# Reordering of the scan's VectorE steps around the token-send steps, with new placement of the last norm pieces

A Trainium2 kernel in raw Bass, reviewed for correctness before it was run.

## The reference

~~~python
import numpy as np
import jax
import jax.numpy as jnp
def _softmax(x, axis=-1):
    return jax.nn.softmax(x, axis=axis)
def _gelu(x):
    return jax.nn.gelu(x, approximate=True)
def _silu(x):
    return jax.nn.silu(x)
def _sigmoid(x):
    return jax.nn.sigmoid(x)
def _layernorm(x, axis=-1, eps=1e-05):
    m = jnp.mean(x, axis=axis, keepdims=True)
    v = jnp.var(x, axis=axis, keepdims=True)
    return (x - m) / jnp.sqrt(v + eps)
def _scatter_add(tgt, idx, src, axis=0):
    return tgt.at[idx].add(src)
def _segment_sum(src, seg, n):
    return jax.ops.segment_sum(src, seg, n)
kernel_name = 'mk_recurrent_d1_jaxref_r4_19575c'
def setup_inputs(seed: int=0):
    np.random.seed(seed)
    _w = jnp.asarray
    def _L0_attn_setup():
        import jax, jax.numpy as jnp
        import numpy as np
        def soft_clamp(x, lo, hi, sharpness):
            c = (hi + lo) / 2.0
            r = (hi - lo) / 2.0
            xn = (x - c) / (r + 1e-08)
            return jnp.tanh(xn * sharpness) / sharpness * r + c
        key = jax.random.key(seed)
        ks = jax.random.split(key, 7)
        B, L, D, N = (2, 512, 256, 16)
        x = jax.random.normal(ks[0], (B, L, D), dtype=jnp.float32)
        Wdt = jax.random.normal(ks[1], (D, D), dtype=jnp.float32) * 0.02
        bdt = jnp.full((D,), -2.0, dtype=jnp.float32)
        WB = jax.random.normal(ks[2], (N, D), dtype=jnp.float32) * (1.0 / np.sqrt(D))
        WC = jax.random.normal(ks[3], (N, D), dtype=jnp.float32) * (1.0 / np.sqrt(D))
        A_log = jax.random.normal(ks[4], (D, N), dtype=jnp.float32) * 0.1
        Dp = jnp.full((D,), 0.1, dtype=jnp.float32)
        return {'x': x, 'Wdt': Wdt, 'bdt': bdt, 'WB': WB, 'WC': WC, 'A_log': A_log, 'Dp': Dp}
    _L0_attn_in = _L0_attn_setup()
    def _L0_ffn_setup():
        import jax, jax.numpy as jnp
        import numpy as np
        import math
        N_EXP = 8
        TOP_K = 2
        CAPACITY_FACTOR = 1.25
        def _capacity(num_tokens):
            cap = math.floor(TOP_K * CAPACITY_FACTOR * num_tokens / N_EXP)
            cap += cap % 2
            return int(cap)
        key = jax.random.key(seed)
        k1, k2, k3, k4 = jax.random.split(key, 4)
        B, C, d = (4, 256, 256)
        x = jax.random.normal(k1, (B, C, d), dtype=jnp.float32)
        w_g = jax.random.normal(k2, (d, N_EXP), dtype=jnp.float32) * 0.02
        c_fc = jax.random.normal(k3, (N_EXP, d, 4 * d), dtype=jnp.float32) * 0.02
        c_proj = jax.random.normal(k4, (N_EXP, 4 * d, d), dtype=jnp.float32) * 0.02
        return {'x': x, 'w_g': w_g, 'c_fc': c_fc, 'c_proj': c_proj}
    _L0_ffn_in = _L0_ffn_setup()
    _d = {'L0_attn_x': _L0_attn_in['x'], 'L0_attn_Wdt': _L0_attn_in['Wdt'], 'L0_attn_bdt': _L0_attn_in['bdt'], 'L0_attn_WB': _L0_attn_in['WB'], 'L0_attn_WC': _L0_attn_in['WC'], 'L0_attn_A_log': _L0_attn_in['A_log'], 'L0_attn_Dp': _L0_attn_in['Dp'], 'L0_ffn_w_g': _L0_ffn_in['w_g'], 'L0_ffn_c_fc': _L0_ffn_in['c_fc'], 'L0_ffn_c_proj': _L0_ffn_in['c_proj']}
    _x0 = _d['L0_attn_x']
    _d['L0_attn_x'] = jax.random.normal(jax.random.fold_in(jax.random.key(seed), 1), (4, 1024, 256), dtype=_x0.dtype)
    del _x0
    return _d
def reference(L0_attn_x, L0_attn_Wdt, L0_attn_bdt, L0_attn_WB, L0_attn_WC, L0_attn_A_log, L0_attn_Dp, L0_ffn_w_g, L0_ffn_c_fc, L0_ffn_c_proj):
    def _L0_attn_ref(x, Wdt, bdt, WB, WC, A_log, Dp):
        import jax, jax.numpy as jnp
        import numpy as np
        def soft_clamp(x, lo, hi, sharpness):
            c = (hi + lo) / 2.0
            r = (hi - lo) / 2.0
            xn = (x - c) / (r + 1e-08)
            return jnp.tanh(xn * sharpness) / sharpness * r + c
        dt = soft_clamp(jax.nn.softplus(x @ Wdt.T + bdt), 0.001, 0.1, 0.5)
        B_param = x @ WB.T
        C_param = x @ WC.T
        A = -jnp.exp(soft_clamp(A_log, -5.0, 5.0, 0.5))
        dt_A = soft_clamp(dt[..., None] * A[None, None], -8.0, 8.0, 0.5)
        dA = jnp.exp(dt_A)
        dB = dt[..., None] * B_param[:, :, None, :]
        dA_t = jnp.moveaxis(dA, 1, 0)
        dB_t = jnp.moveaxis(dB, 1, 0)
        x_t = jnp.moveaxis(x, 1, 0)
        C_t = jnp.moveaxis(C_param, 1, 0)
        h0 = jnp.zeros(x.shape[:1] + (x.shape[2], A.shape[1]), dtype=jnp.float32)
        def step(h, inp):
            dAt, dBt, xt, Ct = inp
            h = dAt * h + dBt * xt[..., None]
            h_norm = jnp.sqrt(jnp.sum(h * h, axis=(1, 2), keepdims=True))
            scale = jnp.minimum(20.0 / (h_norm + 1e-08), 1.0)
            h = h * scale
            y = jnp.einsum('bdn,bn->bd', h, Ct) + Dp * xt
            return (h, y)
        _, ys = jax.lax.scan(step, h0, (dA_t, dB_t, x_t, C_t))
        return jnp.moveaxis(ys, 0, 1)
    def _L0_ffn_ref(x, w_g, c_fc, c_proj):
        import jax, jax.numpy as jnp
        import numpy as np
        import math
        N_EXP = 8
        TOP_K = 2
        CAPACITY_FACTOR = 1.25
        def _capacity(num_tokens):
            cap = math.floor(TOP_K * CAPACITY_FACTOR * num_tokens / N_EXP)
            cap += cap % 2
            return int(cap)
        B, C, d = x.shape
        T = B * C
        cap = _capacity(T)
        xt = x.reshape(T, d)
        logits = xt @ w_g
        top_v, top_i = jax.lax.top_k(logits, TOP_K)
        full = jnp.full_like(logits, -jnp.inf)
        full = full.at[jnp.arange(T)[:, None], top_i].set(top_v)
        probs = jax.nn.softmax(full, axis=-1)
        exp_mask = jax.nn.one_hot(top_i, N_EXP, dtype=jnp.int32)
        exp_mask = jnp.transpose(exp_mask, (1, 0, 2))
        exp_rank = jnp.cumsum(exp_mask.reshape(TOP_K * T, N_EXP), axis=0) - 1
        exp_rank = exp_rank.reshape(TOP_K, T, N_EXP)
        exp_mask = exp_mask * (exp_rank < cap).astype(jnp.int32)
        exp_rank = jnp.sum(exp_mask * exp_rank, axis=-1)
        exp_weights = exp_mask.astype(x.dtype) * probs[None]
        rank_oh = jax.nn.one_hot(exp_rank, cap, dtype=x.dtype)
        cb_weight = jnp.einsum('kte,ktc->tec', exp_weights, rank_oh)
        sec_mask = (cb_weight != 0).astype(x.dtype)
        exp_batches = jnp.einsum('tec,td->ecd', sec_mask, xt)
        h = jax.nn.gelu(jnp.einsum('ecd,edf->ecf', exp_batches, c_fc), approximate=False)
        exp_out = jnp.einsum('ecf,efd->ecd', h, c_proj)
        out = cb_weight.reshape(T, N_EXP * cap) @ exp_out.reshape(N_EXP * cap, d)
        return out.reshape(B, C, d)
    x = L0_attn_x
    xn = _layernorm(x, axis=-1)
    s = _L0_attn_ref(xn, L0_attn_Wdt, L0_attn_bdt, L0_attn_WB, L0_attn_WC, L0_attn_A_log, L0_attn_Dp)
    g = _silu(_L0_ffn_ref(xn, L0_ffn_w_g, L0_ffn_c_fc, L0_ffn_c_proj))
    x = x + s * g
    return x
_drawn_inputs = setup_inputs
def setup_inputs(seed=0):
    import zlib
    import numpy as np
    out = dict(_drawn_inputs(seed))
    spreads = {'L0_attn_bdt': (-2.0, 0.6), 'L0_attn_Dp': (0.10000000149011612, 0.6)}
    factors = {'L0_attn_Wdt': 8.0, 'L0_attn_A_log': 8.0}
    for name, (base, spread) in spreads.items():
        noise = np.random.default_rng([zlib.crc32(name.encode()), seed]).standard_normal(out[name].shape)
        drawn = base * np.exp(spread * noise) if base else spread * noise
        out[name] = jnp.asarray(drawn.astype(out[name].dtype))
    for name, factor in factors.items():
        out[name] = (out[name] * factor).astype(out[name].dtype)
    return out
~~~

## The kernel before

This version passed the check below.

Parts that the change does not touch are left out, as marked.

~~~python
import math
from contextlib import ExitStack
import concourse.bass as bass
from concourse import mybir
NB, NT, D, NS = 4, 1024, 256, 16
NE, CAP, FF = 8, 1280, 1024
P = 128
DH = D // P
TOK = NB * NT
TILES = TOK // P
CH = NT // P
HALF = 64
NHALF = NT // HALF
BLK = 16
NBLK = NT // BLK
BPB = P // BLK
QUAD = 4
QPB = BLK // QUAD
RING = 2 * BLK
SLOTS = NE * CAP
TS = 256
TPE = CAP // TS
SC = SLOTS // P
EC = CAP // P
YPAD = 2 * BLK
FC = FF // P
CLAMP = 20.0
DT_LO, DT_HI, SHARP = 0.001, 0.1, 0.5
DT_C, DT_R = (DT_HI + DT_LO) / 2, (DT_HI - DT_LO) / 2
DT_K = DT_R / SHARP
Z_TOP = 2.0
HALVES = NT // HALF
WIN = 2 * QUAD - 1
NG = NB * DH
PREP_BANKS = (4, 5)
CONSTS = 17
PIECES = 16
CRING = 4 * HALF
def build(nc, x, wdtT, bdt, wb, wc, a_log, dpar, w_g, c_fc, c_proj, out):
    f32, bf16, i32 = mybir.dt.float32, mybir.dt.bfloat16, mybir.dt.int32
    ALU, ACT, AX = mybir.AluOpType, mybir.ActivationFunctionType, mybir.AxisListType
    ctx = ExitStack()
    span = lambda first, count: slice(first, first + count)
    with ctx:
        def sb(name, shape, dt=f32):
            return ctx.enter_context(nc.sbuf_tensor(name, shape, dt))
        def sem(name):
            return ctx.enter_context(nc.semaphore(name))
        xnd = nc.dram_tensor("xnd", (TOK, D), f32, kind="Internal").ap()
        xg = nc.dram_tensor("xg", (SLOTS + P, D), f32, kind="Internal").ap()
        yg = nc.dram_tensor("yg", (SLOTS + P, D), f32, kind="Internal").ap()
        xts = nc.dram_tensor("xts", (CH, P, DH, NB, P), f32, kind="Internal").ap()
        ys = nc.dram_tensor("ys", (NT + YPAD, NB, D), f32, kind="Internal").ap()
# ... lines 54 to 68 left out
        ARENA = 40816
# ... lines 70 to 75 left out
        SD = NB * DH * HALF
        tanhb = take(2 * P * HALF).rearrange("p (f s t) -> p f s t", f=2, t=HALF)
        stage = take(2 * 2 * SD).rearrange("p (f w s) -> p f w s", f=2, w=2)
        da = take(RING * P).rearrange("p (t d) -> p t d", d=P)
        ur = take(RING * P).rearrange("p (t d) -> p t d", d=P)
        hr_at = at[0]
        hr = take(RING * P).rearrange("p (t d) -> p t d", d=P)
        win = take(BLK * NG * WIN).rearrange("p (t c g) -> p t c g", g=NG, c=WIN)
        xt = take(DH * TS).rearrange("p (k s) -> p k s", k=DH)
# ... lines 85 to 89 left out
        xin = take(P)
        vv = take(P)
        junk = take(2 * P).rearrange("p (f d) -> p f d", f=2)
        horner = take(2)
        qv = horner[:, 1:2]
        ac = take(2)
        mx = take(1)
        sv = take(RING * 2).rearrange("p (t w) -> p t w", w=2)
        cs = take(2 * BLK * DH).rearrange("p (f t k) -> p f t k", f=2, k=DH)
        terms = take(RING * 4).rearrange("p (t w) -> p t w", w=4)
        prep_at = at[0]
        wdt_sb = take(DH * D).rearrange("p (k m) -> p k m", k=DH)
# ... lines 102 to 115 left out
        xnT = arena[:, 18432:26624].rearrange("p (i k b t) -> p i k b t", i=CH, k=DH, b=NB)
        at2 = [hr_at + RING * P + BLK * NG * WIN]
        def lay(n):
            at2[0] += n
            assert at2[0] <= hr_at + RING * P + BLK * NG * WIN + DH * TS + FC * TS + 2 * D, at2[0]
            return arena[:, at2[0] - n:at2[0]]
        wg_sb = lay(DH * 32).rearrange("p (k m) -> p k m", k=DH)
# ... lines 123 to 125 left out
        JT = TILES
# ... lines 127 to 146 left out
        homes = [(0, rows_of(wf.rearrange("p k f -> p (k f)"))), (8, rows_of(wp.rearrange("p k d -> p (k d)"))),
                 (16, rows_of(hid.rearrange("p k s -> p (k s)"))), (24, rows_of(xt.rearrange("p k s -> p (k s)"))),
                 (26, yrow), (28, xrow[:, :, :]), (30, rows_of(wf.rearrange("p k f -> p (k f)"))[:, 0:2])]
        home_of = lambda j: max(n for n, (first, _) in enumerate(homes) if first <= j)
        by_chunk = "p (i b d) -> p i b d"
        flat = lambda a: a.rearrange("p k d -> p (k d)")
# ... lines 153 to 160 left out
        ps = [ctx.enter_context(nc.psum_tensor(f"ps{i}", [P, 512], f32)) for i in range(8)]
# ... lines 162 to 209 left out
        T_ready = sem("T_ready")
        h_ready = sem("h_ready")
        q_ready = sem("q_ready")
        v_ready = sem("v_ready")
        m_ready = sem("m_ready")
        s_ready = sem("s_ready")
        ac_ready = sem("ac_ready")
        ta_ps = sem("ta_ps")
# ... lines 218 to 228 left out
        decay_ready = sem("decay_ready")
        y_out = sem("y_out")
        xrow_in = sem("xrow_in")
        xt_tp = sem("xt_tp")
        xt_in = sem("xt_in")
        mm1_ps = sem("mm1_ps")
        gelu_done = sem("gelu_done")
        mm2_ps = sem("mm2_ps")
        ye_sb = sem("ye_sb")
        ye_out = sem("ye_out")
        wf_in = sem("wf_in")
        wp_in = sem("wp_in")
        g_in = [sem(f"g_in{k}") for k in range(3)]
        x_in = [sem(f"x_in{k}") for k in range(CH)]
        y_in = [sem(f"y_in{k}") for k in range(CH)]
        dg_ready = sem("dg_ready")
        comb_ps = sem("comb_ps")
        silu_done = sem("silu_done")
        f_mul = sem("f_mul")
        o_ready = sem("o_ready")
        o_out = sem("o_out")
        xn_tok = x.rearrange("b (i p) d -> p b i d", p=P)
        ys_tok = ys[YPAD:].rearrange("(i p) b d -> p i b d", p=P)
        out_tok = out.rearrange("b (i p) d -> p b i d", p=P)
        work = []
        for m in range(NE):
            work += [("turn", m * TPE, 0, 1)]
            for i in range(m * TPE, (m + 1) * TPE):
                work += [("up", i, j, 4) for j in range(FC // 2)]
                work += [("turn", i + 1, 0, 1)] if (i + 1) % TPE else []
                work += [("down", i, c, 8) for c in range(2)]
        QUADS, MOE_AT, MOE_QUADS, COMBINE_AT, LAST_HALF = NT // QUAD, 41, 230, 237, 240
        n = 0
        total = sum(w[3] for w in work)
        by_quad = [[] for _ in range(QUADS)]
        for w in work:
            by_quad[MOE_AT + (n + w[3] // 2) * (MOE_QUADS - MOE_AT) // total].append(w)
            n += w[3]
        assert not any(by_quad[MOE_QUADS:])
        SEND_AT, FETCH_AT = 16, 930
        at_step = {SEND_AT + 2 * n: ("send", n) for n in range(2 * TILES)}
        at_step.update({FETCH_AT + n: ("fetch", n) for n in range(2 * TILES)})
        moved = [[] for _ in range(NBLK)]
        for qd, items in enumerate(by_quad):
            moved[qd // QPB] += [(kind, i) for kind, i, j, _ in items if kind == "turn" or (kind == "down" and j == 1)]
        first_up = {next(q for q, items in enumerate(by_quad) if ("up", m * TPE, 0, 4) in items) // QPB: m for m in range(NE)}
        assert len(first_up) == NE
        def source(h):
            if h < 2:
                return xnT[:, 0, :, :, h * HALF:(h + 1) * HALF]
            return xch[:, h // 2 % 2, :, :, h % 2 * HALF:(h % 2 + 1) * HALF]
        delayed = sorted(k + 1 for k in at_step)
        input_at, norm_at = {}, {}
        for h in range(2, HALVES):
            for table, pieces, lo_, hi_ in ((input_at, PIECES, (4 * h - 6) * BLK + 10, (4 * h - 4) * BLK), (norm_at, 2, (4 * h - 2) * BLK, (4 * h - 1) * BLK)):
                free_ = [k for k in delayed if lo_ <= k < hi_ and k not in input_at and k not in norm_at]
                spare = [k for k in range(lo_, hi_) if k not in free_ and k not in input_at and k not in norm_at]
                chosen = sorted((free_ + spare)[:pieces])
                assert len(chosen) == pieces, (h, lo_, hi_)
                for c, k in enumerate(chosen):
                    table[k] = (h, c)
        block = ctx.enter_context(nc.Block())
        @block.sync
        def _(sp):
            for i in range(CH):
                sp.dma_start(xnat[:, :, i, :], xn_tok[:, :, i, :]).then_inc(ld_x[i], 16)
                if i == 0:
                    sp.dma_start(wdt_sb, wdtT.rearrange("(k p) m -> p k m", p=P)).then_inc(ld_w, 16)
            sp.wait_ge(memz, 1)
            sp.dma_start(yg[SLOTS:SLOTS + P, :], zeros[:, 0:D]).then_inc(padz, 16)
            def clear(i):
                sp.dma_start(xg[i * NT:(i + 1) * NT, :].rearrange("(r p) d -> p r d", p=P),
                             zeros[:, 0:D].unsqueeze(1).broadcast_to([P, CH, D])).then_inc(moe_zero, 16)
            clear(0)
            clear(1)
            for i in range(CH):
                sp.wait_ge(xn_ready, i + 1)
                sp.dma_start(xnd.rearrange("(b i p) d -> p b i d", p=P, i=CH)[:, :, i, :], xnat[:, :, i, :]).then_inc(xn_out, 16)
                if i >= 1:
                    sp.wait_ge(xt_sb, i + 1)
                    sp.dma_start(xts[i], xnT[:, i]).then_inc(xT_out, 16)
            def load_chunk(i):
                sp.dma_start(xch[:, i % 2], xts[i]).then_inc(xch_in[i % 2], 16)
            sp.wait_ge(xT_out, 16 * (CH - 1))
            load_chunk(1)
            def load_rows(n):
                first, home = homes[n]
                count = home.shape[1]
                sp.dma_start(home, xnd[first * P:(first + count) * P, :].rearrange("(j p) d -> p j d", p=P)).then_inc(tile_in[n], 16)
            sp.wait_ge(padz, 16)
            sp.sem_inc(y_out, 1)
            for i in range(2, SLOTS // NT):
                clear(i)
            sp.wait_ge(xn_out, 16 * CH)
            load_rows(0)
            sp.wait_ge(route_ready, 1)
            for n in range(1, 6):
                load_rows(n)
            def store_y(n, at):
                sp.wait_ge(y_sb, n + 1)
                sp.dma_start(ys[at, :, :].rearrange("t b (k d) -> (t b k) d", k=DH), ysb).then_inc(y_out, 16)
            def move_rows(kind, i):
                if kind == "turn" and i == 0:
                    sp.wait_ge(sent, 16 * 2 * TILES)
                    sp.dma_start(xrow[:, :, :], xg[0:TS, :].rearrange("(c p) d -> p c d", p=P)).then_inc(xrow_in, 16)
                if kind == "turn" and i + 1 < NE * TPE:
                    sp.wait_ge(xt_tp, i + 1)
                    sp.dma_start(xrow[:, :, :], xg[(i + 1) * TS:(i + 2) * TS, :].rearrange("(c p) d -> p c d", p=P)).then_inc(xrow_in, 16)
                if kind == "down":
                    sp.wait_ge(ye_sb, i + 2)
                    sp.dma_start(yg[i * TS:(i + 1) * TS, :].rearrange("(c p) d -> p c d", p=P), yrow).then_inc(ye_out, 16)
            for blk in range(NBLK):
                if blk in first_up:
# ... lines 342 to 347 left out
                    sp.dma_start(wp, c_proj[m].rearrange("(k p) d -> p k d", p=P)).then_inc(wp_in, 16)
                if blk % 8 == 2 and blk // 8 + 2 < CH:
                    i = blk // 8 + 2
                    if i >= 3:
# ... lines 352 to 380 left out
        def _(pool):
# ... lines 382 to 420 left out
            def send(n):
                j, k = divmod(n, 2)
                first, home = homes[home_of(j)]
                g.indirect_dma_start(out=xg, out_offset=bass.IndirectOffsetOnAxis(ap=slot_of[:, k, j:j + 1], axis=0),
                                     in_=home[:, j - first, :], in_offset=None).then_inc(sent, 16)
            def fetch(n):
                i, k, b = n // 8, n // 4 % 2, n % 4
                g.indirect_dma_start(out=pair_in[i % 3][:, k, b, :], out_offset=None, in_=yg,
                                     in_offset=bass.IndirectOffsetOnAxis(ap=slot_of[:, k, b * CH + i:b * CH + i + 1], axis=0))\
                    .then_inc(g_in[i % 3], 16)
            g.memset(sv, 1.0).then_inc(init_win, 1)
            g.memset(hr, 0.0).then_inc(h_ready, 1)
            g.memset(win, 0.0).then_inc(init_win, 1)
            pool.wait_ge(init_win, 2)
            pool.sem_inc(win_ready, 1)
            pool.sem_inc(s_ready, BLK)
            def scale_of(slot, count):
                pool.wait_ge(m_ready, count)
                g.tensor_tensor(sv[:, slot, 1:2], mx, neghalf[:, 0:1], ALU.pow).then_inc(s_ready, 1)
            def scaled_c(half, ccols, count, blk):
                pool.wait_ge(s_ready, count)
                pool.wait_ge(win_ready, max(1, blk - 1))
                g.tensor_tensor(cs[:, blk % 2], ccols, sv[:, half * BLK:(half + 1) * BLK, 1:2].broadcast_to([P, BLK, DH]), ALU.mult)\
                    .then_inc(cs_ready, 1)
            for step in range(NT):
                kind, n = at_step.get(step, ("", 0))
                scale_of((step - 1) % RING, step + 1 + BLK)
                if step % BLK == 0:
                    scaled_c(1 - step // BLK % 2, ccol[:, span((step - BLK) % CRING, BLK), :], step + 1 + BLK, step // BLK + 1)
                if kind == "send":
                    if n == 0:
                        pool.wait_ge(moe_zero, 16 * (SLOTS // NT))
                    else:
                        pool.wait_ge(sent, 16 * n)
                    pool.wait_ge(tile_in[home_of(n // 2)], 16)
                elif kind == "fetch":
                    if n == 0:
                        pool.wait_ge(padz, 16)
                        pool.wait_ge(ye_out, 16 * NE * TPE)
                    if n == 2 * 8:
                        pool.wait_ge(norm_ready, 2 * HALVES)
                    if n % 8 == 0 and n // 8 >= 3:
                        pool.wait_ge(comb_ps, 2 * (n // 8 - 2))
                if kind == "send":
                    send(n)
                elif kind == "fetch":
                    fetch(n)
            scale_of(RING - 1, NT + 1 + BLK)
            scaled_c(1, ccol[:, span((NT - BLK) % CRING, BLK), :], NT + 1 + BLK, NBLK + 1)
        @block.vector
        def _(dve):
# ... lines 472 to 478 left out
            def statistics(i):
# ... lines 480 to 485 left out
                link(last)
                v.tensor_scalar(vare[:, i, :], mvt[:, :, i, 1], 1e-5, None, ALU.add).then_inc(stat_ready, 1)
            def normalize(i):
                dve.wait_ge(rstd_ready, i + 1)
                for b in range(NB):
                    j = b * CH + i
                    last = v.tensor_scalar(xnat[:, b, i, :], xnat[:, b, i, :], mv[:, j, 0:1], rstd[:, j:j + 1],
                                           ALU.subtract, ALU.mult)
                last.then_inc(xn_ready, 1)
            def input_piece(h, c):
# ... lines 496 to 499 left out
                v.tensor_tensor(stage[:, h % 2, 1, :].rearrange("p (t b k) -> p k b t", b=NB, k=DH)[:, k, b, span(t0, HALF // 2)],
                                stage[:, h % 2, 0, :].rearrange("p (k b t) -> p k b t", b=NB, k=DH)[:, k, b, span(t0, HALF // 2)],
                                source(h)[:, k, b, span(t0, HALF // 2)], ALU.mult).then_inc(du_ready, 1)
            def scan_input(h, c):
                k, pair = c // 2, slice(c % 2 * 2, c % 2 * 2 + 2)
                dve.wait_ge(th_ready, h + 1)
                v.tensor_tensor(stage[:, h % 2, 1, :].rearrange("p (t b k) -> p k b t", b=NB, k=DH)[:, k, pair, :],
                                stage[:, h % 2, 0, :].rearrange("p (k b t) -> p k b t", b=NB, k=DH)[:, k, pair, :],
                                source(h)[:, k, pair, :], ALU.mult).then_inc(du_ready, PIECES // 4)
            def norm_of_input(h, c):
                part = span(c * (HALF // 2), HALF // 2)
                if c == 0:
                    dve.wait_ge(sums_ready, h + 1)
                v.scalar_tensor_tensor(be[:, span(h * HALF + c * (HALF // 2), HALF // 2), 0], sqsum[:, h % 2, 0, part], 1.0 / CLAMP ** 2,
                                       sqsum[:, h % 2, 1, part], ALU.mult, ALU.mult).then_inc(norm_ready, 1)
            for s_, c_ in ((T_ready, BLK), (v_ready, BLK), (ac_ready, BLK), (m_ready, BLK), (h_ready, BLK), (q_ready, BLK)):
                dve.sem_inc(s_, c_)
            v.memset(qv, 1.0).then_inc(q_ready, 1)
            statistics(0)
            for i in range(CH):
                if i + 1 < CH:
                    statistics(i + 1)
                normalize(i)
                if i == 0:
                    dve.wait_ge(a_exp, 1)
                    v.tensor_scalar(a16[:, :], alog, -DT_K / 16.0, None, ALU.mult).then_inc(a_ready, 1)
            for h in range(2):
                for c in range(4):
                    scan_input(h, c)
            dve.wait_ge(consts, CONSTS)
            hops = [0]
            def hop(ins):
                hops[0] += 1
                ins.then_inc(rt_chain, 1)
                dve.wait_ge(rt_chain, hops[0])
            hop(v.tensor_copy(iom, iom_i))
            hop(v.tensor_copy(rowid, rowid_i))
            hop(v.tensor_scalar(nowhere, rowid[:, 0, 0:1], float(2 * TOK + SLOTS), None, ALU.add))
            dve.wait_ge(lg_ps, 1)
            hop(v.tensor_copy(lg.rearrange("p e (b i) -> p e b i", b=NB), ps[6][:, 0:NE * JT].rearrange("p (i b e) -> p e b i", b=NB, e=NE)))
            for k in range(2):
                cur = lg if k == 0 else lgw
                hop(v.tensor_reduce(out=top[:, k, :], in_=cur.rearrange("p e j -> p j e"), axis=AX.X, op=ALU.max))
                hop(v.tensor_tensor(tmp, cur, top[:, k, :].unsqueeze(1).broadcast_to([P, NE, JT]), ALU.is_equal))
                hop(v.tensor_tensor(tmp, tmp, iom, ALU.mult))
                hop(v.tensor_reduce(out=eix[:, k, :], in_=tmp.rearrange("p e j -> p j e"), axis=AX.X, op=ALU.min))
                v.tensor_tensor(ohf[:, :, k, :], iom, eix[:, k, :].unsqueeze(1).broadcast_to([P, NE, JT]), ALU.is_equal).then_inc(rt_in, 1)
                if k == 0:
                    dve.wait_ge(rt_in, 1)
                    hop(v.scalar_tensor_tensor(lgw, ohf[:, :, 0, :], -3e38, lg, ALU.mult, ALU.add))
            v.tensor_tensor(pw[:, 0, :], top[:, 1, :], top[:, 0, :], ALU.subtract).then_inc(gap_ready, 1)
            for h in range(2):
                for c in range(2):
                    norm_of_input(h, c)
            dve.wait_ge(gap_exp, 1)
            hop(v.tensor_scalar(pw[:, 1, :], pw[:, 3, :], 1.0, None, ALU.add))
            hop(v.reciprocal(pw[:, 2, :], pw[:, 1, :]))
            hop(v.tensor_tensor(pw[:, 3, :], pw[:, 3, :], pw[:, 2, :], ALU.mult))
            dve.wait_ge(rank_ps, 1)
            kj = "p e k j -> p (e k j)"
            hop(v.tensor_copy(tot, ps[6][:, :].rearrange("p (e k j) -> p e k j", e=NE, k=2)))
            hop(v.tensor_tensor_scan(inc.rearrange(kj), keepm.rearrange(kj), tot.rearrange(kj), 0.0, ALU.mult, ALU.add))
            hop(v.tensor_tensor(inc, inc, tot, ALU.subtract))
            hop(v.tensor_tensor(inc, inc, ps[7][:, :].rearrange("p (e k j) -> p e k j", e=NE, k=2), ALU.add))
            hop(v.tensor_tensor(inc, inc, ohf, ALU.mult))
            hop(v.tensor_reduce(out=rank, in_=inc.rearrange("p e k j -> p k j e"), axis=AX.X, op=ALU.add))
            hop(v.tensor_scalar(keep, rank, float(CAP), None, ALU.is_lt))
            hop(v.tensor_scalar(eix, eix, float(NE), float(CAP), ALU.add, ALU.mult))
            hop(v.tensor_tensor(rank, rank, eix, ALU.add))
            hop(v.scalar_tensor_tensor(rank, rank, nowhere, keep, ALU.subtract, ALU.mult))
            hop(v.tensor_scalar(rank, rank, nowhere, None, ALU.add))
            v.tensor_copy(slot_of[:, :, :], rank).then_inc(rt_out, 1)
            v.tensor_tensor(wsel[:, :, :], pw[:, 2:4, :], keep, ALU.mult).then_inc(route_ready, 1)
            def following(slot, before, now):
                dve.wait_ge(T_ready, now)
                v.tensor_tensor_scan(horner, sv[:, before, 1:2].broadcast_to([P, 2]), terms[:, slot, 1:3], terms[:, slot, 0:1],
                                     ALU.mult, ALU.add).then_inc(q_ready, 1)
            sending = {k for k, (kind, _) in at_step.items() if kind == "send"}
            dve.wait_ge(s_ready, BLK)
            dve.wait_ge(u_done, 2)
            for m in range(CH):
                for k in range(P):
                    slot, before = k % RING, (k - 1) % RING
                    now = m * P + (k + 1 + BLK)
                    step = m * P + k
                    if step in sending:
                        dve.wait_ge(q_ready, now)
                        v.tensor_scalar(mx, qv, 1.0, None, ALU.max).then_inc(m_ready, 1)
                    dve.wait_ge(h_ready, now)
                    v.tensor_tensor(vv, hr[:, before, :], da[:, slot, :], ALU.mult).then_inc(v_ready, 1)
                    if step not in sending:
                        dve.wait_ge(q_ready, now)
                        v.tensor_scalar(mx, qv, 1.0, None, ALU.max).then_inc(m_ready, 1)
                    dve.wait_ge(v_ready, now)
                    v.tensor_tensor_reduce(out=junk[:, 0, :], in0=vv, in1=ur[:, slot, :], scale=2.0 / CLAMP ** 2, scalar=0.0,
                                           op0=ALU.mult, op1=ALU.add, accum_out=ac[:, 1:2])
                    if k % QUAD == QUAD - 1:
                        dve.wait_ge(u_done, m * (P // QUAD) + (k // QUAD + 3))
                    elif k % BLK == 0:
                        dve.wait_ge(y_done, m * BPB + (k // BLK + 2))
                    v.tensor_tensor_reduce(out=junk[:, 1, :], in0=vv, in1=vv, scale=1.0 / CLAMP ** 2, scalar=0.0,
                                           op0=ALU.mult, op1=ALU.add, accum_out=ac[:, 0:1]).then_inc(ac_ready, 1)
                    if step in input_at:
                        input_piece(*input_at[step])
                    elif step in norm_at:
                        norm_of_input(*norm_at[step])
                    dve.wait_ge(ac_ready, now)
                    v.tensor_reduce(out=terms[:, slot, 0:2], in_=ac.unsqueeze(2).broadcast_to([P, 2, 32]), axis=AX.X, op=ALU.add,
                                    apply_transpose=True).then_inc(T_ready, 1)
                    dve.wait_ge(s_ready, now)
                    if step + 1 in sending:
                        following(slot, before, now)
                    v.scalar_tensor_tensor(hr[:, slot, :], vv, sv[:, before, 1:2], ur[:, slot, :], ALU.mult, ALU.add)\
                        .then_inc(h_ready, 1)
                    if step + 1 not in sending:
                        following(slot, before, now)
            dve.wait_ge(q_ready, NT + 1 + BLK)
            v.tensor_scalar(mx, qv, 1.0, None, ALU.max).then_inc(m_ready, 1)
            def gated(i):
                dve.wait_ge(y_in[i], 16)
                dve.wait_ge(silu_done, 2 * (i + 1))
                v.tensor_tensor(yl[:, i], yl[:, i], gate[i], ALU.mult).then_inc(f_mul, 1)
            def onto_input(i):
                dve.wait_ge(x_in[i], 16)
                dve.wait_ge(f_mul, i + 1)
                v.tensor_tensor(xl[:, i], xl[:, i], yl[:, i], ALU.add).then_inc(o_ready, 1)
            gated(0)
            for i in range(CH - 1):
                if i + 1 < CH - 1:
                    gated(i + 1)
                onto_input(i)
            gated(CH - 1)
            onto_input(CH - 1)
        @block.scalar
        def _(act):
            a = nc.scalar
            links = [1]
            def link(ins):
                links[0] += 1
                ins.then_inc(act_chain, 1)
                act.wait_ge(act_chain, links[0])
            act.dma_start(wb_sb, wb.rearrange("(k p) m -> p k m", p=P)).then_inc(ld_w, 16)
            act.wait_ge(wc_zero, 1)
            for v_ in range(2):
                act.dma_start(wc_sb[:, v_, :, v_ * NS:(v_ + 1) * NS], wc.rearrange("(k p) m -> p k m", p=P)[:, :, v_ * NS:(v_ + 1) * NS])\
                    .then_inc(ld_w, 16)
            act.wait_ge(wg_zero, 1)
            act.dma_start(wg_sb[:, :, 0:NE], w_g.rearrange("(k p) m -> p k m", p=P)).then_inc(ld_w, 16)
            act.dma_start(alog.rearrange("p (k n) -> p k n", k=DH), a_log.rearrange("(k p) n -> p k n", p=P)).then_inc(ld_v, 16)
            act.dma_start(bdt_sb, bdt.rearrange("(k p) -> p k", p=P), allow_slow_non_contiguous=True).then_inc(ld_v, 16)
            act.dma_start(dsb, dpar.rearrange("(k p) -> p k", p=P), allow_slow_non_contiguous=True).then_inc(ld_v, 16)
            act.wait_ge(ld_v, 48)
            act.wait_ge(consts, CONSTS)
            a.activation(bdt_sb, bdt_sb, ACT.Copy, scale=-1.0, bias=Z_TOP).then_inc(act_chain, 1)
            a.activation(alog, alog, ACT.Tanh, scale=0.1).then_inc(a_tanh, 1)
            act.wait_ge(a_tanh, 1)
            a.activation(alog, alog, ACT.Exp, scale=10.0).then_inc(a_exp, 1)
            a.preload_act_table_set("natural_log_exp_and_others")
            def turned(i):
                act.wait_ge(xt_ps, i + 1)
                for k in range(DH):
                    last = a.activation(xnT[:, i, k].rearrange("p b t -> p (b t)"), ps[k][:, :], ACT.Copy)
                last.then_inc(xt_sb, 1)
            def logits_out(i):
                act.wait_ge(lgt_ps, i + 1)
                a.activation(lgt[:, i % 2], ps[2 + i % 2][:, 0:P], ACT.Copy).then_inc(lgt_sb, 1)
            act.wait_ge(act_chain, 1)
            def logs_of(h, bank):
                act.wait_ge(z_ps, h + 1)
                flat = stage[:, h % 2, 0, :]
# ... lines 670 to 787 left out
            for blk in range(NBLK):
                half, f = blk % 2, blk // 4 % 2
                act.wait_ge(q_ready, blk * BLK + 1)
                if blk % 4 == 0:
                    act.wait_ge(norm_ready, 2 * (blk // 4 + 1))
                a.activation(terms[:, half * BLK:(half + 1) * BLK, 2:4], be[:, span(blk * BLK, BLK), :],
                             ACT.Copy).then_inc(be_stage, 1)
                for q in range(QPB):
                    t = half * BLK + q * QUAD
                    quad = blk * QPB + q
                    if q == 0 and blk > 0:
                        windows(blk)
                    if q == 1:
                        y_out_of_psum(blk)
                    act.wait_ge(ta_ps, quad + 2)
                    a.activation(da[:, t:t + QUAD, :].rearrange("p t d -> p (t d)"), ps[q % 2][:, :], ACT.Copy)\
                        .then_inc(da_done, 1)
                    if q == 0:
                        act.wait_ge(be_stage, blk + 1)
                    act.wait_ge(tu_ps, quad + 1)
                    for j in range(QUAD):
                        last = a.activation(ur[:, t + j, :], ps[2][:, j * P:(j + 1) * P], ACT.Copy,
                                            scale=terms[:, t + j, 3:4])
                    last.then_inc(u_done, 1)
                    if blk % 4 == 0 and 0 < blk and q == 0:
                        for c in range(2, 4):
                            decay_op(f, c)
                    if blk % 4 == 0 and 0 < blk and q == 0 and blk // 4 + 2 < HALVES:
                        logs_of(blk // 4 + 2, 6)
                    for kind, i, j, _ in by_quad[quad]:
                        if kind == "up":
# ... lines 819 to 821 left out
                            a.activation(hid[:, 2 * j:2 * j + 2, :].rearrange("p c s -> p (c s)"), ps[4 + j % 2][:, :],
                                         ACT.Gelu).then_inc(gelu_done, 1)
                        elif kind == "turn":
                            act.wait_ge(xt_tp, i + 1)
                            a.activation(xt.rearrange("p k s -> p (k s)"), ps[6][:, :], ACT.Copy).then_inc(xt_in, 1)
                        elif j == 1:
                            act.wait_ge(mm2_ps, i * 2 + 3)
                            if i == 0:
                                act.wait_ge(sent, 16 * 2 * TILES)
                            else:
                                act.wait_ge(ye_out, 16 * i)
                            a.activation(yrow.rearrange("p c d -> p (c d)"), ps[7][:, :], ACT.Copy).then_inc(ye_sb, 1)
# ... lines 834 to 838 left out
                    if 0 <= quad - COMBINE_AT - 1 < 2 * CH:
                        gate_of(quad - COMBINE_AT - 1)
                    if blk % 4 == 0 and blk > 0 and q == 1 and blk // 4 + 2 < HALVES:
                        b_and_c_out(blk // 4 + 2, 6)
                    if blk % 4 == 1 and q == 0 and 2 <= blk // 4 + 1 < HALVES:
                        sums_out(blk // 4 + 1, 6)
                    if q == QPB - 1 and blk + 1 < NBLK:
                        inputs_out_of_psum(blk + 1)
                    if blk + 4 < NBLK and quad % 16 < 15:
                        if blk % 4 == 0 and q == 0:
                            act.wait_ge(th_ready, blk // 4 + 2)
                            act.wait_ge(ta_ps, blk // 4 * (HALF // QUAD) + 1)
# ... lines 851 to 854 left out
                        if quad % 16 == 14:
                            last.then_inc(tanh_done, 1)
                    elif blk + 4 < NBLK:
                        act.wait_ge(tanh_done, blk // 4 + 2)
                        a.preload_act_table_set("natural_log_exp_and_others")
                        for c in range(2):
                            decay_op(1 - f, c)
                    if q == 2 and blk < 3:
                        decay_op(0, blk + 1)
                    if q == 2 and blk % 4 == 1 and 2 <= (blk + 3) // 4 < HALVES:
                        skip_of((blk + 3) // 4)
                    if blk == 0 and q == 1:
                        logs_of(2, 6)
                    if blk == 0 and q == 2:
                        b_and_c_out(2, 6)
                if blk % 4 == 2 and blk // 4 + 2 < HALVES:
                    soft_clamp(blk // 4 + 2)
                if blk % 4 == 0 and 2 <= blk // 4 + 1 < HALVES:
                    squares_of(blk // 4 + 1)
            act.wait_ge(u_done, QUADS + 1)
# ... lines 875 to 879 left out
        def _(pe):
# ... lines 881 to 963 left out
            def output(n, count, half):
                pe.wait_ge(win_ready, n + 1)
                pe.wait_ge(h_ready, count)
                if n < 2:
                    t.matmul(ps[3][:, 0:P], ident[:, :], zeros[:, 0:P], start=True, stop=False)
                else:
                    h, c = divmod(n - 2, HALF // BLK)
                    pe.wait_ge(dn_ready, h + 1)
                    t.matmul(ps[3][:, 0:P], dnat[:, h % 2, c * P:(c + 1) * P], ident[:, :], start=True, stop=False)
                for j in range(QUAD):
                    for c in range(QPB):
                        step = c * QUAD + j
                        last = t.matmul(ps[3][32 * c:32 * c + 32, 0:P],
                                        win[:, step, QUAD - 1 - j:2 * QUAD - 1 - j, :].rearrange("p c g -> p (c g)"),
                                        hr[:, half * BLK + step, :], start=False, stop=j == QUAD - 1)
                last.then_inc(y_done, 1)
            def combine(n):
# ... lines 981 to 993 left out
            for blk in range(NBLK):
                f = blk // 4 % 2
                pe.wait_ge(decay_ready, blk + 1)
                for q in range(QPB):
                    quad = blk * QPB + q
                    if q == 1:
                        output(blk, max(1, blk) * BLK + 1, blk % 2)
                    pe.wait_ge(da_done, quad + 1)
                    for j in range(QUAD):
# ... lines 1003 to 1011 left out
                    for kind, i, j, _ in by_quad[quad]:
                        if kind == "up":
# ... lines 1014 to 1023 left out
                            last.then_inc(mm1_ps, 1)
                        elif kind == "turn":
                            pe.wait_ge(xrow_in, 16 * (i + 1))
                            after_evictions()
                            turn_rows().then_inc(xt_tp, 1)
                            turns = i + 1
                        else:
                            if j == 0:
                                if i % TPE == 0:
# ... lines 1033 to 1044 left out
                    if 2 <= h < HALVES:
                        if turns:
                            pe.wait_ge(xt_in, turns)
                        after_evictions()
                        if blk % 4 == 3 or (blk == 0 and q == 1):
                            pe.wait_ge(xch_in[h // 2 % 2], 16 * ((h // 2 + 1) // 2))
                            time_rates(h, 6)
                            waiting = [z_used, h + 1]
                        elif blk % 4 == 0:
                            b_and_c(h, 6)
                            waiting = [bc_used, h + 1]
                        else:
                            sums_of_squares(h, 6)
                            waiting = [sums_ready, h + 1]
# ... lines 1059 to 1067 left out
def kernel(**inputs):
# ... lines 1069 to 1089 left out
    for name, a in laid.items():
        a = _np.ascontiguousarray(a)
        arrays[f"in_{name}"] = a
        args.append(nc.dram_tensor(f"in_{name}", a.shape, _mybir.dt.from_np(a.dtype), kind="ExternalInput").ap())
    out = nc.dram_tensor("out_0", (NB, NT, D), _mybir.dt.float32, kind="ExternalOutput").ap()
# ... lines 1095 to 1098 left out
~~~

## The change

During steps 16 to 142, every even step has GpSimd issue an indirect send, which delays the GpSimd power that yields the clamp scale for the following step. The change splits the step into `maximum`, `product`, `update` and `following`. On a send step it runs the state update early and carries the norm polynomial into the next step, behind that step's product, so VectorE has work while GpSimd is busy. The preferred steps for the input and norm pieces (`free_`) also leave out steps that themselves carry a send or fetch.

~~~diff
--- before.py
+++ after.py
@@ -280,9 +280,9 @@
         delayed = sorted(k + 1 for k in at_step)
         input_at, norm_at = {}, {}
         for h in range(2, HALVES):
             for table, pieces, lo_, hi_ in ((input_at, PIECES, (4 * h - 6) * BLK + 10, (4 * h - 4) * BLK), (norm_at, 2, (4 * h - 2) * BLK, (4 * h - 1) * BLK)):
-                free_ = [k for k in delayed if lo_ <= k < hi_ and k not in input_at and k not in norm_at]
+                free_ = [k for k in delayed if k not in at_step and lo_ <= k < hi_ and k not in input_at and k not in norm_at]
                 spare = [k for k in range(lo_, hi_) if k not in free_ and k not in input_at and k not in norm_at]
                 chosen = sorted((free_ + spare)[:pieces])
                 assert len(chosen) == pieces, (h, lo_, hi_)
                 for c, k in enumerate(chosen):
@@ -569,8 +569,17 @@
             hop(v.scalar_tensor_tensor(rank, rank, nowhere, keep, ALU.subtract, ALU.mult))
             hop(v.tensor_scalar(rank, rank, nowhere, None, ALU.add))
             v.tensor_copy(slot_of[:, :, :], rank).then_inc(rt_out, 1)
             v.tensor_tensor(wsel[:, :, :], pw[:, 2:4, :], keep, ALU.mult).then_inc(route_ready, 1)
+            def maximum(now):
+                dve.wait_ge(q_ready, now)
+                v.tensor_scalar(mx, qv, 1.0, None, ALU.max).then_inc(m_ready, 1)
+            def product(slot, before, now):
+                dve.wait_ge(h_ready, now)
+                v.tensor_tensor(vv, hr[:, before, :], da[:, slot, :], ALU.mult).then_inc(v_ready, 1)
+            def update(slot, before, now):
+                dve.wait_ge(s_ready, now)
+                v.scalar_tensor_tensor(hr[:, slot, :], vv, sv[:, before, 1:2], ur[:, slot, :], ALU.mult, ALU.add).then_inc(h_ready, 1)
             def following(slot, before, now):
                 dve.wait_ge(T_ready, now)
                 v.tensor_tensor_scan(horner, sv[:, before, 1:2].broadcast_to([P, 2]), terms[:, slot, 1:3], terms[:, slot, 0:1],
                                      ALU.mult, ALU.add).then_inc(q_ready, 1)
@@ -582,37 +591,44 @@
                     slot, before = k % RING, (k - 1) % RING
                     now = m * P + (k + 1 + BLK)
                     step = m * P + k
                     if step in sending:
-                        dve.wait_ge(q_ready, now)
-                        v.tensor_scalar(mx, qv, 1.0, None, ALU.max).then_inc(m_ready, 1)
-                    dve.wait_ge(h_ready, now)
-                    v.tensor_tensor(vv, hr[:, before, :], da[:, slot, :], ALU.mult).then_inc(v_ready, 1)
-                    if step not in sending:
-                        dve.wait_ge(q_ready, now)
-                        v.tensor_scalar(mx, qv, 1.0, None, ALU.max).then_inc(m_ready, 1)
+                        maximum(now)
+                    product(slot, before, now)
+                    if step - 1 in sending:
+                        following(slot - 1, (slot - 2) % RING, now - 1)
+                    if step not in sending and step - 1 not in sending:
+                        maximum(now)
                     dve.wait_ge(v_ready, now)
                     v.tensor_tensor_reduce(out=junk[:, 0, :], in0=vv, in1=ur[:, slot, :], scale=2.0 / CLAMP ** 2, scalar=0.0,
                                            op0=ALU.mult, op1=ALU.add, accum_out=ac[:, 1:2])
+                    if step - 1 in sending:
+                        maximum(now)
                     if k % QUAD == QUAD - 1:
                         dve.wait_ge(u_done, m * (P // QUAD) + (k // QUAD + 3))
                     elif k % BLK == 0:
                         dve.wait_ge(y_done, m * BPB + (k // BLK + 2))
                     v.tensor_tensor_reduce(out=junk[:, 1, :], in0=vv, in1=vv, scale=1.0 / CLAMP ** 2, scalar=0.0,
                                            op0=ALU.mult, op1=ALU.add, accum_out=ac[:, 0:1]).then_inc(ac_ready, 1)
+                    if step in sending:
+                        update(slot, before, now)
                     if step in input_at:
                         input_piece(*input_at[step])
                     elif step in norm_at:
                         norm_of_input(*norm_at[step])
                     dve.wait_ge(ac_ready, now)
                     v.tensor_reduce(out=terms[:, slot, 0:2], in_=ac.unsqueeze(2).broadcast_to([P, 2, 32]), axis=AX.X, op=ALU.add,
                                     apply_transpose=True).then_inc(T_ready, 1)
-                    dve.wait_ge(s_ready, now)
-                    if step + 1 in sending:
+                    if step in sending:
+                        continue
+                    if step - 1 in sending:
                         following(slot, before, now)
-                    v.scalar_tensor_tensor(hr[:, slot, :], vv, sv[:, before, 1:2], ur[:, slot, :], ALU.mult, ALU.add)\
-                        .then_inc(h_ready, 1)
-                    if step + 1 not in sending:
+                        update(slot, before, now)
+                    elif step + 1 in sending:
+                        following(slot, before, now)
+                        update(slot, before, now)
+                    else:
+                        update(slot, before, now)
                         following(slot, before, now)
             dve.wait_ge(q_ready, NT + 1 + BLK)
             v.tensor_scalar(mx, qv, 1.0, None, ALU.max).then_inc(m_ready, 1)
             def gated(i):
~~~

## The check

The check is the build for the chip, then a run in the instruction-level simulator with its race detector on. The run must end, and the outputs must be finite and agree with the reference within bounds. The ways it can end:

A. it passes
B. a data race: two accesses to the same memory (SBUF, PSUM or DRAM) that nothing orders, a PSUM bank conflict among them
C. a semaphore race: a wait that different increments can meet, or an increment or clear that is not ordered with a wait and can change what the wait sees
D. deadlock or hang: instructions wait on each other for ever, whether the build finds the cycle, the simulator stops, or the run times out
E. NaN or inf turns up in an output or on the way
F. wrong values: finite, but they differ from the reference by more than the check allows
G. a read of memory that was never written or still holds another tile's data, or an access out of bounds
H. the build refuses the kernel: no space, an operand or instruction that the hardware rules do not allow, or a check of the builder such as low-precision accumulation
I. the chip stops the program with an error

## The review, before the run

**Step order.** `sending` is {16, 18, …, 142}. Write `now = step + 17`.
- Even send step S: maximum, product, two reductions, update, transposed reduce, `continue`.
- Odd step S+1: product, `following` for S, first reduction, maximum, second reduction, transposed reduce, `following` for S+1, update.
- Step 15 takes the `elif step + 1 in sending` branch: `following`, then update.

**`sv`, the scale ring (least trust).**
- GpSimd writes `sv[:, slot, 1:2]` in `scale_of((step - 1) % RING, step + 1 + BLK)` and then increments `s_ready`.
- VectorE reads it in two places: `update`, as `sv[:, before, 1:2]`, and `following`, as `sv[:, before, 1:2].broadcast_to([P, 2])`.
- In the old code one `dve.wait_ge(s_ready, now)` stood ahead of both readers. That line is gone; the wait now lives only inside `update`.
- `following` waits only on `T_ready`, which VectorE itself increments.

Where `update` runs first, the read in `following` is covered:
- The plain branch runs `update` and then `following`, so it is safe.
- The deferred call `following(slot - 1, (slot - 2) % RING, now - 1)` reads `sv[S-1]`. `update` at S already waited for `s_ready >= S+17`, so it is safe.

The other two branches call `following(slot, before, now)` before `update`:
- **Step 15:** it reads `sv[14]`. GpSimd writes that slot after `m_ready >= 32` and signals with `s_ready = 32`. VectorE's first wait for 32 comes one instruction later, inside `update`.
- **Step 17:** it reads `sv[16]`. GpSimd writes it at its step 17, after `m_ready >= 34`, and that step is queued behind `send(0)`. VectorE has last seen `s_ready >= 33`.
- The same holds at every odd step through 143, so 65 steps in all.

No other path closes this.
- `u_done >= 6` at step 15 comes from ScalarE copies of `ur`, which do not depend on this scale.
- `y_done` is waited for only at multiples of 16.
- `cs_ready` is signalled at GpSimd steps that are multiples of 16, so its next signal comes after the maximum of a later step.
- The Trainium skill, "Trainium Architecture — The Big Picture", says the engines run in parallel and synchronize only through semaphores. The GpSimd write and VectorE read are therefore unordered.

If the read comes early, it sees the scale of 32 steps before, or the 1.0 from `g.memset(sv, 1.0)` on the first trip. That equals the right value while the clamp is inactive, so the numbers could survive. The unordered pair remains either way.

**Checked and found safe.**
- `mx`: each maximum follows an `update` of the previous step, whose `s_ready` wait proves GpSimd has read the old value.
- `vv`: `product` at S+1 waits on `h_ready`, which `update` at S increments after reading `vv`; `ac_ready` covers the reductions.
- `ac`: the deferred `following` waits for `T_ready` of S before the next reduction overwrites `ac`.
- `horner`: the maximum at S+1 waits for `q_ready >= S+18`, exactly what the deferred call provides.
- Counts: each step has one increment of `q_ready`, `m_ready`, `h_ready` and `T_ready`. The final wait for `NT + 1 + BLK` is met.
- `terms` reuse: ScalarE waits for `q_ready >= 16*blk + 1`. The last step of a block is odd and never deferred.
- Deadlock: on a send step `scale_of` precedes `send`, and the maximum comes first on VectorE, so `update` can be satisfied.
- Indices: `slot - 1` is taken only for odd slots, so it never goes negative.
- Piece placement: the last norm pieces move from steps 931 and 932 to 928 and 929. These are within `lo_` and `hi_`, like the earlier halves without sends, and before ScalarE needs them at block 60.
- No new shapes, dtypes or PSUM banks appear.

Chances: A 4%, B 88%, C 2%, D 2%, E 0.5%, F 2.5%, G 0.5%, H 0.3%, I 0.2%.

Forecast: B.

## The result

The version failed with a data race.

~~~text
RaceCondition: Single-core race (core 0)
READ(arena) without proper synchronization with prior op WRITE(arena) which is Pool instruction #53, but this READ is only synchronized with Pool instructions through #52.
Prior Instruction I-593 :  PL TensorTensor wait:S[m_ready]>=32 out=[dt.float32@arena_set+35362:[[40816, 128], [1, 1]]] in=[dt.float32@arena_set+35332:[[40816, 128], [1, 1]], dt.float32@neghalf_set:[[4, 128], [1, 1]]] op=AluOpType.pow  update:S[s_ready]++1
Current Instruction I-3769 : DVE TensorScalarPtr wait:S[T_ready]>=32 out=[dt.float32@arena_set+35328:[[40816, 128], [1, 2]]] in=[dt.float32@arena_set+35362:[[40816, 128], [0, 2]], dt.float32@arena_set+35521:[[40816, 128], [1, 1]], dt.float32@arena_set+35522:[[40816, 128], [1, 2]]] op0=AluOpType.mult reverse0=False op1=AluOpType.add reverse1=False apply_transpose=False is_tensor_scalar_addr=False is_scalar_tensor_tensor=True is_tensor_tensor_scan=True negate_second_output=False  update:S[q_ready]++1
~~~

## The repair

A later version passed the same check. Against the failing version:

~~~diff
--- before.py
+++ after.py
@@ -614,22 +614,20 @@
                     if step in input_at:
                         input_piece(*input_at[step])
                     elif step in norm_at:
                         norm_of_input(*norm_at[step])
                     dve.wait_ge(ac_ready, now)
                     v.tensor_reduce(out=terms[:, slot, 0:2], in_=ac.unsqueeze(2).broadcast_to([P, 2, 32]), axis=AX.X, op=ALU.add,
                                     apply_transpose=True).then_inc(T_ready, 1)
                     if step in sending:
                         continue
-                    if step - 1 in sending:
-                        following(slot, before, now)
-                        update(slot, before, now)
-                    elif step + 1 in sending:
+                    if step - 1 in sending or step + 1 in sending:
+                        dve.wait_ge(s_ready, now)
                         following(slot, before, now)
                         update(slot, before, now)
                     else:
                         update(slot, before, now)
                         following(slot, before, now)
             dve.wait_ge(q_ready, NT + 1 + BLK)
             v.tensor_scalar(mx, qv, 1.0, None, ALU.max).then_inc(m_ready, 1)
             def gated(i):
                 dve.wait_ge(y_in[i], 16)
~~~

## Why

**The lines.** GpSimd writes the scale ring with `g.tensor_tensor(sv[:, slot, 1:2], mx, neghalf[:, 0:1], ALU.pow).then_inc(s_ready, 1)`. VectorE reads it in `update` and in `following`. Before the change one `dve.wait_ge(s_ready, now)` stood ahead of both. The change moved that wait inside `update`, while `following` waits only with `dve.wait_ge(T_ready, now)`. `T_ready` is raised by VectorE's own transposed reduce, so it says nothing about GpSimd beyond what VectorE has already waited for. Two branches then call `following(slot, before, now)` ahead of `update(slot, before, now)`.

**Placing the message.**
- The reader is a VectorE scan with `wait:S[T_ready]>=32`. In the scan loop `now` is step + 17, so a plain call has step 15. A deferred call would need an odd send step, and the send steps are even.
- The scan's output, arena column 35328, is `horner`. The takes after it are `ac` (2), `mx` (1), `sv` (64), `cs` (64) and `terms`.
- So `mx` is at 35332, which the GpSimd instruction reads.
- `sv` starts at 35333, and `sv[:, slot, 1]` is at 35334 + 2·slot. Column 35362 is slot 14.
- `terms` starts at 35461. Columns 35521 and 35522 are the first two entries of slot 15.

The reader is therefore `following(15, 14, 32)`, in the branch `elif step + 1 in sending`, because step 16 is the first send. The writer waits for `m_ready` 32, which is `scale_of(14, 32)` at GpSimd step 15.

**Order of events.** `s_ready` starts at 16 and gains one per `scale_of`, so this write raises it to 32. VectorE last waited for 31, in the `update` of step 14. The code asks for 32 only in the `update` right after the scan. VectorE is thus ordered behind the preceding scale write and not behind this one, which agrees with "only synchronized with Pool instructions through #52".

The `u_done` wait in step 15 asks for ScalarE copies of `ur`, and those do not depend on this scale.

**Other trips.** By the code, every odd step from 17 to 143 has the same gap, through `if step - 1 in sending`. There the GpSimd write also queues behind the send of the step before. The message reports the step 15 pair alone, so these were not seen.

The deferred call for a send step is covered, because the `update` of that send step already waited. The plain branch is covered, because `update` comes first.

**The repair.** The effective line is `dve.wait_ge(s_ready, now)` ahead of `following` and `update`. It makes VectorE wait for exactly the increment attached to the write it is about to read, so it cures the race.

The merged condition `step - 1 in sending or step + 1 in sending` brings both faulty branches under that wait; their bodies were already identical. The wait inside `update` becomes redundant on that path. The wait adds no cycle, since the `maximum` that GpSimd needs comes earlier in the same step, and the repaired version passed.

The placement of input and norm pieces, the early `update` on send steps and the deferred `following` stay unchanged in the repair. They are in the version that passed, so none of them is the fault.

**Not settled.** No run shows which value the early read saw, or whether the outputs would have left the bounds.

## On a chip

It can do harm: GpSimd and VectorE run in parallel and are ordered only by semaphores (Trainium skill, "Trainium Architecture — The Big Picture"), so the scan may take the scale of 32 steps earlier, or the 1.0 of `g.memset(sv, 1.0)` on the first lap of the ring. By the code the norm polynomial is wrong only where that differs from the new scale, so an inactive clamp would hide it. How often it would happen on a chip is not shown.

## The review in hindsight

The review named the fault and its first trip. The deciding step was to ask, for each reader of `sv`, which wait stood ahead of it after the code was split: "That line is gone; the wait now lives only inside `update`." It then sorted the four call orders. It cleared the plain branch and the deferred call and left the two branches where `following` comes first. Its numbers for step 15, slot 14 and `m_ready >= 32`, agree with the columns and the wait values in the message.

It also looked for a roundabout order through `u_done`, `y_done` and `cs_ready` before it settled on a race. It kept the question of values apart from the question of order, which is why it chose B over F even though a stale scale could equal the right one. No real flaw shows in the steps that led to the forecast.

## What to carry to other kernels

When one wait that guarded several instructions is moved into a helper with one of them, list every other reader of the same data and check each call order for a wait on the writer's semaphore. A wait on a semaphore that the reading engine alone raises adds no order against another engine's write beyond what the reading engine has already waited for. Compare the count the writer's increment reaches with the highest count the reader has already waited for; one short is a race unless another path orders the pair, even when the very next instruction waits for the right count.
